# Score matmul contraction in the attention maxima stage split into three 32-row partition slices

A Trainium2 kernel in Tile, reviewed for correctness before it was run.

## The reference

~~~python
import numpy as np
import jax
import jax.numpy as jnp
def _softmax(x, axis=-1):
    return jax.nn.softmax(x, axis=axis)
def _gelu(x):
    return jax.nn.gelu(x, approximate=True)
def _silu(x):
    return jax.nn.silu(x)
def _sigmoid(x):
    return jax.nn.sigmoid(x)
def _layernorm(x, axis=-1, eps=1e-05):
    m = jnp.mean(x, axis=axis, keepdims=True)
    v = jnp.var(x, axis=axis, keepdims=True)
    return (x - m) / jnp.sqrt(v + eps)
def _scatter_add(tgt, idx, src, axis=0):
    return tgt.at[idx].add(src)
def _segment_sum(src, seg, n):
    return jax.ops.segment_sum(src, seg, n)
kernel_name = 'mk_sandwich_d1_jaxref_r4_da796e'
def setup_inputs(seed: int=0):
    np.random.seed(seed)
    _w = jnp.asarray
    def _L0_attn_setup():
        import jax, jax.numpy as jnp
        import numpy as np
        N_HEAD = 16
        N_EMBED = 512
        N_BLOCK = 512
        THETA = 10000.0
        def _rope_cos_sin(n_head, head_dim):
            freqs = THETA ** (-(jnp.arange(0, head_dim, 2, dtype=jnp.float32) / head_dim))
            t = jnp.arange(n_head, dtype=jnp.float32)
            ang = jnp.outer(t, freqs)
            return (jnp.cos(ang)[None, :, None, :], jnp.sin(ang)[None, :, None, :])
        def _apply_rope(x, cos, sin):
            B, H, T, hd = x.shape
            xp = x.reshape(B, H, T, hd // 2, 2)
            a, b = (xp[..., 0], xp[..., 1])
            out = jnp.stack([a * cos - b * sin, a * sin + b * cos], axis=-1)
            return out.reshape(B, H, T, hd)
        key = jax.random.key(seed)
        ks = jax.random.split(key, 5)
        E = N_EMBED
        x = jax.random.normal(ks[0], (2, 512, E), dtype=jnp.float32)
        s = 1.0 / np.sqrt(E)
        w_attn = jax.random.normal(ks[1], (E, 3 * E), dtype=jnp.float32) * s
        b_attn = jnp.zeros((3 * E,), dtype=jnp.float32)
        w_proj = jax.random.normal(ks[2], (E, E), dtype=jnp.float32) * s
        b_proj = jnp.zeros((E,), dtype=jnp.float32)
        return {'x': x, 'w_attn': w_attn, 'b_attn': b_attn, 'w_proj': w_proj, 'b_proj': b_proj}
    _L0_attn_in = _L0_attn_setup()
    def _L0_ffn_setup():
        import jax, jax.numpy as jnp
        import numpy as np
        EPS = 1e-06
        Q_B = 128.0
        def layer_norm(x):
            mean = jnp.mean(x, axis=-1, keepdims=True)
            var = jnp.var(x, axis=-1, keepdims=True)
            return (x - mean) / jnp.sqrt(var + EPS)
        def absmax_quant(x):
            gamma = jnp.max(jnp.abs(x), axis=-1, keepdims=True)
            x_hat = jnp.clip(x * Q_B / gamma, -Q_B + EPS, Q_B - EPS)
            return x_hat * gamma / Q_B
        def ternarize_weights(w):
            gamma = jnp.mean(jnp.abs(w))
            return jnp.sign(jnp.round(w / (gamma + EPS))) * gamma
        def bitlinear(x, w):
            xn = layer_norm(x)
            x_hat = xn + jax.lax.stop_gradient(absmax_quant(xn) - xn)
            w_hat = w + jax.lax.stop_gradient(ternarize_weights(w) - w)
            return jnp.einsum('bsd,od->bso', x_hat, w_hat)
        key = jax.random.key(seed)
        k1, k2, k3 = jax.random.split(key, 3)
        B, S, D = (4, 512, 512)
        x = jax.random.normal(k1, (B, S, D), dtype=jnp.float32)
        w_fc = jax.random.normal(k2, (4 * D, D), dtype=jnp.float32) / np.sqrt(D)
        w_proj = jax.random.normal(k3, (D, 4 * D), dtype=jnp.float32) / np.sqrt(4 * D)
        return {'x': x, 'w_fc': w_fc, 'w_proj': w_proj}
    _L0_ffn_in = _L0_ffn_setup()
    _d = {'L0_attn_x': _L0_attn_in['x'], 'L0_attn_w_attn': _L0_attn_in['w_attn'], 'L0_attn_b_attn': _L0_attn_in['b_attn'], 'L0_attn_w_proj': _L0_attn_in['w_proj'], 'L0_attn_b_proj': _L0_attn_in['b_proj'], 'L0_ffn_w_fc': _L0_ffn_in['w_fc'], 'L0_ffn_w_proj': _L0_ffn_in['w_proj']}
    _x0 = _d['L0_attn_x']
    _d['L0_attn_x'] = jax.random.normal(jax.random.fold_in(jax.random.key(seed), 1), (8, 512, 512), dtype=_x0.dtype)
    del _x0
    return _d
def reference(L0_attn_x, L0_attn_w_attn, L0_attn_b_attn, L0_attn_w_proj, L0_attn_b_proj, L0_ffn_w_fc, L0_ffn_w_proj):
    def _L0_attn_ref(x, w_attn, b_attn, w_proj, b_proj):
        import jax, jax.numpy as jnp
        import numpy as np
        N_HEAD = 16
        N_EMBED = 512
        N_BLOCK = 512
        THETA = 10000.0
        def _rope_cos_sin(n_head, head_dim):
            freqs = THETA ** (-(jnp.arange(0, head_dim, 2, dtype=jnp.float32) / head_dim))
            t = jnp.arange(n_head, dtype=jnp.float32)
            ang = jnp.outer(t, freqs)
            return (jnp.cos(ang)[None, :, None, :], jnp.sin(ang)[None, :, None, :])
        def _apply_rope(x, cos, sin):
            B, H, T, hd = x.shape
            xp = x.reshape(B, H, T, hd // 2, 2)
            a, b = (xp[..., 0], xp[..., 1])
            out = jnp.stack([a * cos - b * sin, a * sin + b * cos], axis=-1)
            return out.reshape(B, H, T, hd)
        B, T, E = x.shape
        H = N_HEAD
        hd = E // H
        qkv = x @ w_attn + b_attn
        q, k, v = jnp.split(qkv, 3, axis=-1)
        q = q.reshape(B, T, H, hd).transpose(0, 2, 1, 3)
        k = k.reshape(B, T, H, hd).transpose(0, 2, 1, 3)
        v = v.reshape(B, T, H, hd).transpose(0, 2, 1, 3)
        cos, sin = _rope_cos_sin(H, hd)
        q = _apply_rope(q, cos, sin)
        k = _apply_rope(k, cos, sin)
        scores = jnp.einsum('bhtd,bhsd->bhts', q, k)
        causal = jnp.tril(jnp.ones((T, T), dtype=bool))
        scores = jnp.where(causal[None, None], scores, jnp.float32(-jnp.inf))
        attn = jax.nn.softmax(scores, axis=-1) * E ** (-0.5)
        o = jnp.einsum('bhts,bhsd->bhtd', attn, v)
        o = o.transpose(0, 2, 1, 3).reshape(B, T, E)
        return o @ w_proj + b_proj
    def _L0_ffn_ref(x, w_fc, w_proj):
        import jax, jax.numpy as jnp
        import numpy as np
        EPS = 1e-06
        Q_B = 128.0
        def layer_norm(x):
            mean = jnp.mean(x, axis=-1, keepdims=True)
            var = jnp.var(x, axis=-1, keepdims=True)
            return (x - mean) / jnp.sqrt(var + EPS)
        def absmax_quant(x):
            gamma = jnp.max(jnp.abs(x), axis=-1, keepdims=True)
            x_hat = jnp.clip(x * Q_B / gamma, -Q_B + EPS, Q_B - EPS)
            return x_hat * gamma / Q_B
        def ternarize_weights(w):
            gamma = jnp.mean(jnp.abs(w))
            return jnp.sign(jnp.round(w / (gamma + EPS))) * gamma
        def bitlinear(x, w):
            xn = layer_norm(x)
            x_hat = xn + jax.lax.stop_gradient(absmax_quant(xn) - xn)
            w_hat = w + jax.lax.stop_gradient(ternarize_weights(w) - w)
            return jnp.einsum('bsd,od->bso', x_hat, w_hat)
        h = bitlinear(x, w_fc)
        h = jax.nn.gelu(h, approximate=False)
        return bitlinear(h, w_proj)
    x = L0_attn_x
    x = x + _layernorm(_L0_attn_ref(_layernorm(x, axis=-1), L0_attn_w_attn, L0_attn_b_attn, L0_attn_w_proj, L0_attn_b_proj), axis=-1)
    x = x + _layernorm(_L0_ffn_ref(_layernorm(x, axis=-1), L0_ffn_w_fc, L0_ffn_w_proj), axis=-1)
    return x
_drawn_inputs = setup_inputs
def setup_inputs(seed=0):
    import zlib
    import numpy as np
    out = dict(_drawn_inputs(seed))
    spreads = {'L0_attn_b_attn': (0.0, 0.1), 'L0_attn_b_proj': (0.0, 0.1)}
    factors = {}
    for name, (base, spread) in spreads.items():
        noise = np.random.default_rng([zlib.crc32(name.encode()), seed]).standard_normal(out[name].shape)
        drawn = base * np.exp(spread * noise) if base else spread * noise
        out[name] = jnp.asarray(drawn.astype(out[name].dtype))
    for name, factor in factors.items():
        out[name] = (out[name] * factor).astype(out[name].dtype)
    return out
~~~

## The kernel before

This version passed the check below.

~~~python
from contextlib import ExitStack
from itertools import chain
import concourse.bass as bass
import concourse.tile as tile
from concourse import mybir
from concourse.bass import ts
from concourse.masks import make_causal_mask, make_identity
from concourse._compat import with_exitstack
F32 = mybir.dt.float32
F16 = mybir.dt.float16
BF16 = mybir.dt.bfloat16
I32 = mybir.dt.int32
AF = mybir.ActivationFunctionType
ALU = mybir.AluOpType
AX = mybir.AxisListType
PSUM = bass.MemoryType.PSUM
P = 128
N_HEAD = 16
HD = 32
THETA = 10000.0
EPS_LN = 1e-5
EPS_BIT = 1e-6
Q_B = 128.0
Q_S = 32768.0
MASKED = -float(2.0**126)
X_S = 2.0
V_S = 2.0**5
EXP_SHIFT = 5.5
KR = 3 * HD
ORDER = """
tnNtNNNBBNNnNnTNtNNTwtNtwNBnBNHNNNwNBBNBHBRBTNTNNRtNNBNtTtTRHtJTBHNRRHTHJRNJHNtRJTJNRwBtHRtHwNHt
NYRNYTTYHtHJtTBNTHQHTtTIBQTJJtJQHQwYtYQYJQJJBYQwHtQHnHQHJBJJQQQHJJJHQYQJwYHBQHDQwBHHQHJDtQVVKYSH
YVSVStYSASAJVVSJVJtSJnJAtSJASASVNYQASKAQASSVNAQVAQVSAQRNVAQSYSQHSHQJQQDVAQVQSYAVQVASVASVSAQYAVnD
KAWVQSSVAtAQJAnNASAQAQVARWYQWVQKSSQVAYQAVSQVSSVAStSVAYQWAQSASYQWAWAAVVSQAVQNNSWNADQSASNSVYDNAQtN
ASSAADNKWASASNAWAnSNKWSASWAWSWNYAWAAWNSASSNASSWASYSASYAGAASNRSWASDWAAWtAWSAANSnAASGNrSWSWNWVGSAS
VSAAWWWKWARSYAStWASAAASAAWSQAAAQSVGYVSAVYAQSSKWVQSWAQWVAQtASGSNQAWSWSAQSSQAASAAWWSAQVAGVQVQSRSWQ
SYWQASQAADYNSDQSAQSAVWQKAAQQSQVQYWASSASKAtWAVVAWSAWSAQSQRAQAQWYGWSSASDVASQWDAGQSAQSASSWQAGAQWAAW
AQSWtQQSAQSAnrAWYSWKAVVQAYWWASSSQQANSVWQStQVQrWSGYAANGQQAAGQVSAAWQSSVQSDAVASASQAQSWDYWASAPAPPPAn
VSPWWPASSAVSAVVADVSKSWAVFVAWSSVNAWAWWPVFAWSNDSNFVAASAASNWSWNSNWSPSFANSANGSAAGASFPWANASNFAWAWKANS
NAANAPPSSASWWASPWSANPVSAPnSKWASAYXASNXKPAXrFFSAASAPXnSFYNANPAVXXXAXFAFXWSQSQFXFFSWWQSSQZAWSAQQWA
WSASASAAAAQArSQQVQWSXANSXQQSXSAZSDAVAZXAPAXXXYXXZXPSSPWAWSASSPPSGAWAZPAWAZAASVKGZGQZSSQQQQDWVAWZ
ASQSQSVSQZVQZWAQGVPVSQZAAASWQSVAWKVSAWQAQSAASDWQZAVDAQWASKSNNFAWQQVKFSQWZQASSWGVSFGVAQQZAQGQWASC
ZWQASASZWAWQAASSAQSCWASZAWAWFAWSWQQAWCQFCWZFZWASWFSZDVGSCZAVVSAGSCFACSAVSAAZVCSSKCAVSAGWVACVWSSV
AAZVSACVAZVPPPACWPWZSPDSrSASZSWVAQPAZVASWAFQSQAnSQAWNVZAQSWNWAWSKNXSXWAANAANQZVFnSNPXNZSCWNCAWSA
WCZSASSFASGGAFZPXAFAPSSANFSANAASAPSNPCAAAFXXXCXZSVXNAVXWSNZSWAWKWWSACWZFNSCSAWSSDWSCZAWAAASAWWWW
VNDSVACCZSNVWVSVVVASZCVASAVAZSZVCZAZKSASSVAVVZAVSAQASZAQQFQAKAQQQQZWASAFQSWQnWCWSAFQCPAWPSQAAFPS
PWZFrNZPSASCPZACSCXSAAFXZXCASZQSXQSAFNAAFQXAAXAXXFXXQSCFZSCQSZFZAZCZZZXCZXZDZXXCFXQPXZPZCPCSPZCX
ZFDGZGSFASXGXACXPrZWCSAZSASSKASCZCSSCAAFZACAPCWAWSZSCNACWCGZWFWZAAWASASQCSWQAGQCQZQASSQAQSQQZFQS
WCGSGQWWVADWASAQWAWWVWFQKWWWArAZWWAVZQSWQZADQVSGPSQGVZXAAVGSASAKSXZZAVAXZSFXAQPASSVSAVPSSAFAZAXX
PFXAPXCFXZXSZPVZKACFSVASZAZZFFZSVCSDCSACPZAAnSAVSVCZASSCWAVNZSCZASVCQQCAWASZCZZZCWQAWASAQCFQWWQQ
SQSWAZPSQZZPSCADSAPrSWFAZSAWAAPSQPWAWKCAWAWSFASWCSXSXnAQXAPNAASANNXXFXXCSASFGNXXXQSCVAKFZASNSWSW
GDNCWWAAZFNASWASDCVASSAZWACSCAZWZWAWWASZWWWXnAZWVXFAKZZSSVSXZXNCZZSVAZSAVACNKVZVNASACANXFXCXXXPP
PNCANSZZZSAPXSSCSSZACCPAZAFWVSSVACAZSCVFCWNCCWAZNNCWAArAZSWSSVXXZXCXZAZAAVAZCSAZCSVQVVQSnPPNQASQ
ZPZAQNPAPrSGFAQSFWCGGQAWAXQXWZWQZAFXAQPSSXSFXWQQFZXQWZCPSCSSFQADAFZQAQSWZAQAZNSCASZCWQWSCCAFASZD
FAGKSACCGQCZWZAQSWACSSWCAQWGKQASWAWQSQSSZZQAAAASZSQGVQWQXZDXZWWWFWVQZAAAWZCWSFQXCWXAQSQAGGZSANFV
XXFVGXFAQSSAQZXFXVZZFQQXVZSDVASSrPSASZAPVVKSZPSAPVPAZSVVASZVAAAKnVZCFAVCZCZCDDZCSWAWZZWSWSFWWnPA
ZAZVAACSCCSWACKSSZSCAXASPCSAZAAXCXASASPrAPXAPSAXPXSFSXAZZPSFXXQSAXCKSAQQAQSSQAFSQASZQAQSQWSnAQAW
WZWWASAWNWCANZCZAQASAGCSWZZSNWCSCFZQSCANGAZWNZAVWWSWNZAVCNAADSWWSCNSAWCADAXFCXWAWASFZSNWWZXVXSVA
CCAVNAZNAVANWSPPSVSNVPFPXSCFSCSCPXAKZXAAZAZKAFSAXVSSNNSNSrXASACAWVAACFWZVWSCAVXZSCWSCASSAZAPVSVC
VFVZSZAASWCSAnZAQQAQCAQXXFSQAZXQAWSZFASZFAZXPZCPFCZPZCXXZXGGPrFGXZPZSXAZFSXQZSFQQQQWAPSAASFCACSA
QCZSSZSANCASCAADZWCCWZAZDSWZCWGASCCQWZWWFKAWAZWQAWQASQGQCSAZQSSZAQWQQFGZCQSGSQAWQSAQSWQVQSAWAQFA
AKWDAXSAWSWWNWQVWZQXAQSWAVZGQSQVFQAGZSSSSDGASAVQVAQKAZXXAASPZCAANSPSrSNnSVPVASPFAAAAXnXZDXFPXVWQ
WWWPXSWFWSVWAAFQSFSXQAVAQVKQSSZAADFSVQVSAVVQZASQSQSWWZAAASQNWZCQCZANAAASQWZSSNZFZWCWZDSANWCASACZ
CCZGZSASNACACASSCPSAZKCASXZCNSCXAnNFAPAXAZZXNXCNXXCSXZNXFWCNPSWSDAAWKWXANSWZSANAASPCFAANZSNFCnSW
CNGSCZWFCrAWWAAXZCWSWPCAWXSSAWCQXZAWZQQZQQKPZQQQQAAZQSSQSQSAVVZSAQSVACAAAQZASVSSQSSVAVVCQAVFQSXP
ZAQAAZPZFPXXNSXVSZZPZAXNXAKXPCWVSAFAFZWSVCZCCSCZSAZVSCDZAAFZQFASZCCrSQSQAZZAXQXCWFZCWDSZQXQZWCPQ
PPCPKDXGrPGASQQQFAAWAXGPCZAQXGFXWQZXCFNAFSNXPZXSAQQSQZSSSQSFZKCAACSSSZACCCZCACWADWSAQZASZZQWASWW
KQAZCCSFAQZAWQZZAWCZSSAGSQWVZGVQWAWSWWGWVZAVZWWWCSQAAVSCASWrWWAWZFWQSAVSAGAnVQVSGFQSQQQVZGAVSPAA
ZVPPVPZPFAASSVPSAVSnASFVVVSVANAASFAASNVAXXNASAASXAFXSNNANSnXKNXXXXSXNZNASSAZSNCAAACVSAWWWNSWSAWW
ASPWANSWPSWADZPWFWWWZCWAAACSZZGANPSZSACDZZNCNZSCNGASPSSASKXAAXAASZACASACZZQAQZQWSQZSQAZCQCXWAXAW
CQWCAWWAWSSSFCSASFAACSAACASSSCKQSDSFAAACSCAAAXXDXCXXXCZWASCWASCWSWSAWSSWQAQSCZSAVSAWZVrAAAKXZQXA
VCSXQSAPAVZPSFAPSSKPZPPFFAAVFVSrVCASVXASVSVZQSVVZAQSAPAQSAADFZAFZQVWQQZVZXWZWXAXXXZQZZSFWZWQQXQX
VZAZVSSCAQCZZACCSCQZWAZFXPZCCZCZXAZZFSZSCDXFAFCPCPAZFFPXGXZFDSZSXQXFGAXXCZQACSQrZPZQSCGCZCZAWCQC
CWSZZZCCWZPQZZSWQAZFWAZWWCQKQDCZWGACAZSSSWWQFWSWZQAWQAQGDQFCWSGAAKQAQSXQZAWSSQQASXSFASSAQAXSAArA
FSQACSCAAQAQXXXWZXXZAXFSWQGWAFFSAWXVSWFKAVSFWSZWSCAZGCSAGSAVVGZCASCWSSAAVZSZVZCCVCVAFSADPASAZAPZ
XASZAPCAKPXKZWPZCAWWPWASVWCSWVZDVPSZXAZSASPSCFDFVZPXAAXXFPXXSZVPAZSXVZSCFXAZCACSVrSZASZAZCFCFVSW
ZZCCFKCZACZPZSPASACZAWSSPZAASCAPZAXZACWCPXZXXACrXXZXXZAPZFXWWXSPSSPCAKWSZPWSACSZASZZSZAASAACSSCS
SASAFCCWASCWAAAZGSFAZWWCWZWFAPSASCAGWWWWSWFZWCSZGWAPFWAAFZSXSGSAXAAASZXCZAAASXCASASACFXZFXGSFXSA
XXZPCCWZXZACASSZCSWSWASrWZASWAAAASSCKAWAZSWCSZSZAWCWAAWFAWPAZZGSSWZWACZWGSSCAZACASSXSZXXSCAFZAZA
AFGSXAWASFASAAAAZXWCWWWWWXFXXZZXZCXZGXXZCXXCWWCZZWZZZZWrWWCZFWZZGFZGFCCCCCXXGCZFCXFZPZXZCCZXCPXP
PZXFZPPZXFZZXZPCZCFCPFCPPFXZXrZCZXPFCZXFZFPZCCZCXPFPZFCPXZCCXZXXCPCCFCZFXCZFZCrPZZCZZZPFZCFCPXCZ
ZZZXXPFXZXCZXXPFPFXZCCFZXZZPXXZFXZCXZrXCCZXCXZPFZZZZZCZFCFCZXFZZZXZFFXZZFZCZZXFZXZCXZXXZCXCZZCXZ
ZXZCCZZCZCXFXZZCZCXZCZZCZZCCZZXXXZZCXZXCZZXZCCXCCCZZZZCCZZZZCZZCZZCZCZCZCCZCCCCCCCCZCCCCCCCCCCCC
CCCCCCC
"""
@with_exitstack
def block_kernel(
    ctx: ExitStack,
    tc: tile.TileContext,
    x: bass.AP,
    w_attn: bass.AP,
    b_cols: bass.AP,
    w_proj: bass.AP,
    b_proj: bass.AP,
    w_fcT: bass.AP,
    w_outT: bass.AP,
    rope: bass.AP,
    rope_cols: bass.AP,
    out: bass.AP,
):
    nc = tc.nc
    B, T, E = x.shape
    FF = w_fcT.shape[1]
    NT = T // P
    NE = E // P
    NF = FF // P
    NG = N_HEAD // 4
    NPAIR = N_HEAD // 2
    const = ctx.enter_context(tc.tile_pool(name="const", bufs=1))
    x1p = ctx.enter_context(tc.tile_pool(name="x1p", bufs=5))
    act1 = ctx.enter_context(tc.tile_pool(name="act1", bufs=1))
    srcp = ctx.enter_context(tc.tile_pool(name="srcp", bufs=2))
    hp_ = ctx.enter_context(tc.tile_pool(name="hp", bufs=2))
    pp = ctx.enter_context(tc.tile_pool(name="pp", bufs=2))
    rowp = ctx.enter_context(tc.tile_pool(name="rowp", bufs=4))
    tp = ctx.enter_context(tc.tile_pool(name="tp", bufs=2))
    small = ctx.enter_context(tc.tile_pool(name="small", bufs=2))
    dram = ctx.enter_context(tc.tile_pool(name="dram", bufs=3, space=bass.MemoryType.DRAM))
    ps_sc = ctx.enter_context(tc.tile_pool(name="ps_sc", bufs=3, space=PSUM))
    ps_mm = ctx.enter_context(tc.tile_pool(name="ps_mm", bufs=2, space=PSUM))
    def row_tile():
        return rowp.tile([P, 512], F32, tag="row", name="row")
    def mm_tile():
        return ps_mm.tile([P, 512], F32, tag="mm", name="mm")
    def sc_tile():
        return ps_sc.tile([P, 2, 512], F32, tag="sc", name="sc")
    def tiny(n=1, name="tiny"):
        many = {"bufs": 4} if name in ("fsc", "hsc") else {}
        return small.tile([P, n], F32, tag=f"{name}{n}", name=name, **many)
    ident_h = const.tile([P, P], F16)
    make_identity(nc, ident_h)
    ident_b = const.tile([P, P], BF16)
    make_identity(nc, ident_b)
    mask_b = const.tile([P, P], BF16)
    make_causal_mask(nc, mask_b, mask_val=MASKED)
    ones = const.tile([P, P], F32)
    nc.gpsimd.memset(ones, 1.0)
    ones_b = const.tile([P, P], BF16)
    nc.gpsimd.memset(ones_b, 1.0)
    mhalf = const.tile([P, 1], F32)
    nc.gpsimd.memset(mhalf, -0.5)
    def inv_sqrt(dst, var, eps, times=1.0):
        nc.gpsimd.tensor_scalar(dst, var, eps, times**-2, ALU.add, ALU.mult)
        nc.gpsimd.tensor_tensor(dst, dst, mhalf, ALU.pow)
    def stats(name, *rows):
        st = small.tile([P, 4, 6], F32, tag=f"st{name}", name="st")
        mv = tiny(2, f"mv{name}")
        for j, r in enumerate(rows):
            nc.vector.bn_stats(st[:, j, :], r)
        nc.vector.bn_aggr(mv, st[:, : len(rows), :])
        return mv
    def power_below(dst, src):
        nc.vector.tensor_scalar(
            dst.bitcast(I32), src.bitcast(I32), 0x7F800000, None, ALU.bitwise_and
        )
    def root_power(dst, src):
        nc.vector.tensor_scalar(
            dst.bitcast(I32),
            src.bitcast(I32),
            0x7F000000,
            1,
            ALU.bitwise_and,
            ALU.logical_shift_right,
        )
    bcol = const.tile([P, 5 * NE], F32)
    rcol = const.tile([P, 4 * NE], F32)
    bqk = const.tile([P, 2 * NG], F32)
    cs = x1p.tile([P, 2, E // 2], F32, tag="x1", name="cs")
    def qk_biases():
        n = 2 * NE
        t = tiny(n, "bt")
        nc.vector.tensor_tensor(bqk, bcol[:, 0:n], rcol[:, 0:n], ALU.mult)
        nc.vector.tensor_tensor(t, bcol[:, n : 2 * n], rcol[:, n : 2 * n], ALU.mult)
        nc.vector.tensor_tensor(bqk, bqk, t, ALU.add)
        yield
    def rotate(dst, w, c, s, eng):
        wv = w.rearrange("p s (f two) -> p s f two", two=2)
        dv = dst.rearrange("p s (f two) -> p s f two", two=2)
        a, bb = wv[:, :, :, 0], wv[:, :, :, 1]
        shape = [P, w.shape[1], w.shape[2] // 2]
        c, s = (t[:, None, :].to_broadcast(shape) for t in (c, s))
        for n, (x1, x2, op) in enumerate(((c, s, ALU.subtract), (s, c, ALU.add))):
            t = pp.tile([P, 2, *shape[1:]], F32, tag="p", name="rope")
            eng.tensor_tensor(t[:, 0], a, x1, ALU.mult)
            eng.tensor_tensor(t[:, 1], bb, x2, ALU.mult)
            eng.tensor_tensor(dv[:, :, :, n], t[:, 0], t[:, 1], op)
    wr = w_attn.rearrange("(c p) f -> p c f", p=P)
    wqk = {
        (s, g): const.tile([P, 2, E], F16, tag=f"w{'qk'[s]}{g}", name="wqk")
        for s in range(2)
        for g in range(NG)
    }
    qk_top = const.tile([P, 2 * NG], F32)
    e_scale = const.tile([P, NG], F32)
    def load_qk(s, g):
        w = x1p.tile([P, NE, P], F32, tag="x1", name="wraw")
        nc.sync.dma_start(out=w, in_=wr[:, :, s * E + g * P : s * E + (g + 1) * P])
        wraws[s, g] = w
        yield
    wraws = {}
    def make_qk_weights(s, g):
        w = wraws.pop((s, g))
        n = s * NG + g
        sq = tp.tile([P, NE, P], BF16, tag="q", name="sq", bufs=2)
        nc.scalar.activation(
            sq.rearrange("p c f -> p (c f)"), w.rearrange("p c f -> p (c f)"), AF.Square
        )
        yield
        b2 = tiny(name=f"b2{s}")
        nc.vector.tensor_tensor(b2, bqk[:, n : n + 1], bqk[:, n : n + 1], ALU.mult)
        yield
        ps = mm_tile()
        for k in range(NE):
            nc.tensor.matmul(ps[:, 0:P], ones_b, sq[:, k, :], start=(k == 0), stop=(k == NE - 1))
        nc.tensor.matmul(ps[:, P : P + 1], ones, b2, start=True, stop=True)
        yield
        rot = x1p.tile([P, NE, P], F32, tag="x1", name="rot")
        at = slice(g * P // 2, (g + 1) * P // 2)
        rotate(rot, w, cs[:, 0, at], cs[:, 1, at], nc.gpsimd if s else nc.vector)
        rot = rot.rearrange("p c f -> p (c f)")
        yield
        top, sc = tiny(name=f"wtop{s}"), tiny(name=f"wsc{s}")
        nc.vector.tensor_reduce(top, ps[:, 0:P], AX.X, ALU.max)
        nc.vector.scalar_tensor_tensor(
            top, top, 2.0 * E, ps[:, P : P + 1], ALU.mult, ALU.add
        )
        nc.vector.tensor_scalar(top, top, 2.02, 2.0**-60, ALU.mult, ALU.max)
        root_power(top, top)
        nc.vector.reciprocal(sc, top)
        nc.vector.tensor_scalar(sc, sc, 2.0 ** (12 - 65) / X_S, None, ALU.mult)
        yield
        hi, lo = (wqk[s, g][:, h, :] for h in range(2))
        nc.scalar.activation(hi, rot, AF.Copy, scale=sc)
        yield
        nc.vector.scalar_tensor_tensor(lo, rot, sc, hi, ALU.mult, ALU.subtract)
        nc.vector.tensor_scalar(qk_top[:, n : n + 1], top, 2.0 ** (65 - 12), None, ALU.mult)
        nc.vector.tensor_scalar(
            bqk[:, n : n + 1], bqk[:, n : n + 1], sc, X_S, ALU.mult, ALU.mult
        )
        if s:
            nc.vector.tensor_tensor(
                e_scale[:, g : g + 1], qk_top[:, g : g + 1], qk_top[:, n : n + 1], ALU.mult
            )
        yield
    vinv = const.tile([P, NE], F32)
    wv = [const.tile([P, NE, E], F16, tag=f"wv{h}", name="wv") for h in range(2)]
    def make_v_weights():
        raw = hp_.tile([P, NE, E], F32, tag="h", name="wvraw")
        nc.sync.dma_start(out=raw, in_=wr[:, :, 2 * E : 3 * E])
        yield
        tot = sc_tile()[:, 0]
        for k in range(NE):
            sq = tp.tile([P, E], BF16, tag="qT4", name="sq", bufs=2)
            nc.scalar.activation(sq, raw[:, k, :], AF.Square)
            yield
            nc.tensor.matmul(tot, ones_b, sq, start=(k == 0), stop=(k == NE - 1))
            yield
        vs = rowp.tile([P, E], F32, tag="row", name="vs")
        ex = rowp.tile([P, E], F32, tag="row", name="ex")
        nc.vector.tensor_scalar(vs, tot, float(E) * 1.01, 2.0**-100, ALU.mult, ALU.max)
        root_power(ex, vs)
        nc.vector.tensor_scalar(
            vs.bitcast(I32), ex.bitcast(I32), 0x7F800000, None, ALU.bitwise_xor
        )
        nc.vector.tensor_scalar(vs, vs, 2.0 ** (14 - 66) * V_S, None, ALU.mult)
        nc.vector.tensor_scalar(ex, ex, 2.0 ** (65 - 14), None, ALU.mult)
        yield
        for half in range(2):
            at = slice(half * 256, (half + 1) * 256)
            w = raw[:, :, at]
            nc.gpsimd.tensor_tensor(w, w, vs[:, None, at].to_broadcast([P, NE, 256]), ALU.mult)
            yield
            nc.scalar.copy(wv[0][:, :, at], w)
            yield
            nc.gpsimd.tensor_tensor(wv[1][:, :, at], w, wv[0][:, :, at], ALU.subtract)
            yield
        vi = sc_tile()[:, 0]
        for k in range(NE):
            nc.tensor.matmul(
                vi[:, k : k + 1], ex[0:1, ts(k, P)], ones[0:1, 0:1], start=True, stop=True
            )
        yield
        nc.vector.tensor_copy(vinv, vi[:, :NE])
        yield
    bp_bc = const.tile([P, E], F32)
    wp = [const.tile([P, NE, E], F16, tag=f"wp{h}", name="wp") for h in range(2)]
    p_scale = const.tile([P, 1], F32)
    def make_proj_weights():
        raw = hp_.tile([P, NE, E], F32, tag="h", name="wpraw")
        nc.sync.dma_start(out=raw, in_=w_proj.rearrange("(c p) f -> p c f", p=P))
        nc.sync.dma_start(out=bp_bc, in_=b_proj.partition_broadcast(P))
        yield
        add = mm_tile()
        for k in range(NE):
            bv = tp.tile([P, P], F32, tag="qT4", name="bv", bufs=2)
            nc.vector.tensor_scalar(
                bv, ones, bcol[:, 4 * NE + k : 4 * NE + k + 1], None, ALU.mult
            )
            yield
            nc.tensor.matmul(add, bv, raw[:, k, :], start=(k == 0), stop=(k == NE - 1))
            yield
        nc.vector.scalar_tensor_tensor(bp_bc, add, float(E) ** -0.5, bp_bc, ALU.mult, ALU.add)
        yield
        for k in range(NE):
            nc.gpsimd.tensor_scalar(
                raw[:, k, :], raw[:, k, :], vinv[:, k : k + 1], 1.0, ALU.mult, ALU.mult
            )
        yield
        top, sc, m = tiny(name="ptop"), tiny(name="psc"), tiny(name="pm")
        nc.vector.tensor_reduce(
            m, raw.rearrange("p k f -> p (k f)"), AX.X, ALU.max, apply_absolute_value=True
        )
        yield
        tot = mm_tile()[:, 0:1]
        nc.tensor.matmul(tot, ones, m, start=True, stop=True)
        yield
        nc.vector.tensor_scalar(top, tot, 2.0**-34, None, ALU.max)
        power_below(top, top)
        nc.vector.reciprocal(sc, top)
        nc.vector.tensor_scalar(sc, sc, 2.0**14, None, ALU.mult)
        nc.vector.tensor_scalar(p_scale, top, float(E) ** -0.5 * 2.0**-14, None, ALU.mult)
        yield
        nc.scalar.activation(wp[0], raw, AF.Copy, scale=sc)
        yield
        nc.vector.scalar_tensor_tensor(wp[1], raw, sc, wp[0], ALU.mult, ALU.subtract)
        yield
    wfc = const.tile([P, NE, FF], mybir.dt.float8e4)
    wout = const.tile([P, NF, E], mybir.dt.float8e4)
    gqs, thr = {}, {}
    pcs = {}
    def piece(w, i):
        f = w.shape[2]
        if f > 1024:
            c, f0 = divmod(i * 1024, f)
            return w[:, c : c + 1, f0 : f0 + 1024]
        return w[:, i * 1024 // f : (i + 1) * 1024 // f, :]
    def load_piece(n, i, again):
        src = piece((w_fcT, w_outT)[n].rearrange("(c p) f -> p c f", p=P), i)
        t = pcs[n, i, again] = tp.tile(list(src.shape), F32, tag="qT8", name="tw", bufs=4)
        nc.sync.dma_start(out=t, in_=src)
        yield
    tsums = [const.tile([P, NF // 2], F32, tag=f"tsum{n}", name="tsum") for n in range(2)]
    def magnitude(n, i):
        t = pcs.pop((n, i, 0))
        nc.scalar.activation(t, t, AF.Abs, accum_out=tsums[n][:, i : i + 1])
        yield
    def thresholds(n):
        rows = const.tile([P, 1], F32, tag=f"tps{n}", name="tps")
        nc.vector.tensor_reduce(rows, tsums[n], AX.X, ALU.add)
        yield
        tot = mm_tile()
        nc.tensor.matmul(tot[:, 0:1], ones, rows, start=True, stop=True)
        yield
        inv_n = 1.0 / (E * FF)
        half = const.tile([P, 1], F32, tag=f"thalf{n}", name="thalf")
        nhalf = const.tile([P, 1], F32, tag=f"tnhalf{n}", name="tnhalf")
        gq = const.tile([P, 1], F32, tag=f"tgq{n}", name="tgq")
        nc.vector.tensor_scalar(half, tot[:, 0:1], inv_n, EPS_BIT, ALU.mult, ALU.add)
        nc.vector.tensor_scalar(half, half, 0.5, None, ALU.mult)
        nc.vector.tensor_scalar(nhalf, half, -1.0, None, ALU.mult)
        nc.vector.tensor_scalar(gq, tot[:, 0:1], inv_n, 1.0 / Q_S, ALU.mult, ALU.mult)
        gqs[n], thr[n] = gq, (half, nhalf)
        yield
    def ternarize(n, i):
        dst = piece((wfc, wout)[n], i)
        t = pcs.pop((n, i, 1))
        half, nhalf = thr[n]
        neg = tp.tile(list(dst.shape), BF16, tag="q", name="neg", bufs=2)
        nc.gpsimd.tensor_scalar(neg, t, nhalf, None, ALU.is_lt)
        yield
        nc.vector.scalar_tensor_tensor(
            dst, t, half, neg, ALU.is_gt, ALU.subtract, saturate=False
        )
        yield
    NST = 3
    stacks = [const.tile([KR, 2, 2 * T], F16, tag=f"st{n}", name="st") for n in range(NST)]
    vts = [
        const.tile([P, N_HEAD // 2, 2 * HD + 1], F16, tag=f"vt{n}", name="vt") for n in range(2 * NT)
    ]
    def fill_constants():
        for t in vts:
            nc.gpsimd.memset(t[:, :, HD : HD + 1], 1.0)
        yield
    xrows, xTs, srcs, spreads, scores, probs, ons, oTs, xres, x1s, ff = ({} for _ in range(11))
    def load_x(b, c):
        t = xrows[b, c] = row_tile()
        nc.sync.dma_start(out=t, in_=x[b, ts(c, P), :])
        yield
    def prepare_x(b, c):
        xn = xrows.pop((b, c))
        mv = stats("n", xn)
        yield
        r, nm = tiny(name="nr"), tiny(name="nn")
        inv_sqrt(r, mv[:, 1:2], EPS_LN, X_S)
        nc.gpsimd.tensor_scalar(nm, mv[:, 0:1], -1.0, None, ALU.mult)
        nc.gpsimd.tensor_scalar(xn, xn, nm, r, ALU.add, ALU.mult)
        yield
        q = yield from halves(xn)
        if c == 0:
            xTs[b] = act1.tile([P, NT, 2, NE, P], F16, tag="xT", name="xT")
        if b:
            transpose(xTs[b][:, c], q)
            yield
        else:
            for h in range(2):
                ps = ps_mm.tile([P, NE, P], F16, tag="mm", name="xTp")
                for k in range(NE):
                    nc.tensor.transpose(ps[:, k, :], q[:, h, ts(k, P)], ident_h)
                yield
                (nc.vector.tensor_copy if h else nc.scalar.copy)(xTs[b][:, c, h], ps)
                yield
    def transpose(dst, q):
        nc.sync.dma_start_transpose(
            out=dst.rearrange("p h k q -> p (h k) q"), in_=q.rearrange("p h f -> p (h f)")
        )
    def halves(rows):
        q = tp.tile([P, 2, rows.shape[1]], F16, tag="hT", name="hT", bufs=2)
        nc.scalar.copy(q[:, 0], rows)
        yield
        nc.gpsimd.tensor_tensor(q[:, 1], rows, q[:, 0], ALU.subtract)
        yield
        return q
    PASSES = ((0, 0), (1, 0), (0, 1))
    def values(b, half, c):
        xT = xTs[b]
        vt = vts[half * NT + c]
        ps = mm_tile()
        n = 0
        for hw, hx in PASSES:
            for k in range(NE):
                nc.tensor.matmul(
                    ps[:, :256],
                    xT[:, c, hx, k, :],
                    wv[hw][:, k, half * 256 : (half + 1) * 256],
                    start=(n == 0),
                    stop=(n == 3 * NE - 1),
                )
                n += 1
                if n % 6 == 0:
                    yield
        v = ps[:, :256].rearrange("p (h d) -> p h d", d=HD)
        hi = vt[:, :, 0:HD]
        back = 1.0 / (X_S * V_S)
        nc.scalar.activation(hi, v, AF.Copy, scale=back)
        yield
        nc.vector.scalar_tensor_tensor(
            vt[:, :, HD + 1 : 2 * HD + 1], v, back, hi, ALU.mult, ALU.subtract
        )
        yield
    def queries_keys(b, g):
        xT = xTs[b]
        src = srcp.tile([P, 4, T], F16, tag="src", name="src")
        srcs[b, g] = src
        for s in range(2):
            w = wqk[s, g].rearrange("p h (k f) -> p h k f", f=P)
            ps = mm_tile()
            n = 0
            for hw, hx in PASSES:
                for k in range(NE):
                    nc.tensor.matmul(
                        ps,
                        w[:, hw, k, :],
                        xT[:, :, hx, k, :],
                        start=(n == 0),
                        stop=(n == 3 * NE - 1),
                    )
                    n += 1
                    if n % 3 == 0:
                        yield
            bias = bqk[:, s * NG + g : s * NG + g + 1]
            hi, lo = (src[:, 3 * s, :], src[:, 2 - s, :])
            nc.scalar.activation(hi, ps, AF.Identity, bias=bias)
            yield
            nc.vector.scalar_tensor_tensor(lo, ps, bias, hi, ALU.add, ALU.subtract)
            yield
    def spread(b, g):
        src = srcs.pop((b, g))
        d = spreads[b, g] = dram.tile([P, 3, 2, T], F16, tag="d", name="d")
        nc.sync.dma_start(out=d[:, 0:2], in_=src.rearrange("p (n s) t -> p n s t", s=2))
        yield
        nc.sync.dma_start(out=d[:, 2], in_=src[:, 0:4:3, :])
        yield
    def stack(u):
        b, p = divmod(u, NPAIR)
        rows = slice(p % 2 * 2 * HD, (p % 2 + 1) * 2 * HD)
        nc.sync.dma_start(
            out=stacks[u % NST],
            in_=spreads[b, p // 2][rows].rearrange("(j f) n s t -> (f n) j (s t)", j=2),
        )
        yield
    def maxima(u):
        st = stacks[u % NST]
        g = u % NPAIR // 2
        nm = small.tile([P, NT, 2], F32, tag="nmax", name="nmax")
        for i in range(NT):
            n = (i + 1) * P
            sc = sc_tile()
            scores[u, i] = sc[:, :, :n], nm[:, i, :]
            for j in range(2):
                nc.tensor.matmul(
                    sc[:, j, :n],
                    st[:, j, ts(i, P)],
                    st[:, j, T : T + n],
                    start=True,
                    stop=False,
                )
                nc.tensor.matmul(sc[:, j, ts(i, P)], ident_b, mask_b, start=False, stop=True)
            yield
            nc.vector.tensor_reduce(nm[:, i, :], sc[:, :, :n], AX.X, ALU.max, negate=True)
            yield
            (nc.gpsimd if 0 else nc.vector).tensor_scalar(
                nm[:, i, :], nm[:, i, :], e_scale[:, g : g + 1], EXP_SHIFT, ALU.mult, ALU.add
            )
            yield
    PARTS = (0, 0, 0, 1)
    STARTS = (0, 1, 3, 0)
    BLOCKS = (6, 4)
    def probabilities(u):
        g = u % NPAIR // 2
        LOE = "pppp"
        for i in range(NT):
            part = PARTS[i]
            if STARTS[i] == 0:
                shape = [P, 2, 2, BLOCKS[part] * P]
                q = pp.tile(shape, F16, tag=f"ph{part}", name="ph", bufs=1)
            sc, add = scores.pop((u, i))
            p = pp.tile(list(sc.shape), F32, tag="p", name="p")
            for j in range(2):
                nc.scalar.activation(
                    p[:, j, :],
                    sc[:, j, :],
                    AF.Exp,
                    bias=add[:, j : j + 1],
                    scale=e_scale[:, g : g + 1],
                )
            yield
            hi, lo = (q[:, h, :, STARTS[i] * P : (STARTS[i] + i + 1) * P] for h in range(2))
            nc.scalar.copy(hi, p)
            yield
            (nc.gpsimd if LOE[i] == "p" else nc.vector).tensor_tensor(lo, p, hi, ALU.subtract)
            yield
            if STARTS[i] + i + 1 == BLOCKS[part]:
                shape = [P, 2, 2, BLOCKS[part], P]
                probs[u, part] = pp.tile(shape, F16, tag=f"pT{part}", name="pT", bufs=2)
                transpose(
                    probs[u, part].rearrange("p h j k q -> p h (j k) q"),
                    q.rearrange("p h j f -> p h (j f)"),
                )
                yield
    def weighted(u):
        b, p = divmod(u, NPAIR)
        vt = vts[p // 4 * NT : (p // 4 + 1) * NT]
        W1 = HD + 1
        o = sc_tile()
        oo = o[:, :, : NT * 2 * W1].rearrange("p j (i f) -> p j i f", f=2 * W1)
        ov = o[:, :, : NT * 2 * W1].rearrange("p j (i a f) -> p j i a f", a=2, f=W1)
        for j in range(2):
            h = (2 * p + j) % 8
            for i in range(NT):
                blocks = [(c, half, 2 - half) for half in range(2) for c in range(i + 1)]
                for n, (c, half, m) in enumerate(blocks):
                    width = m * HD + 1
                    nc.tensor.matmul(
                        oo[:, j, i, :width],
                        probs[u, PARTS[i]][:, half, j, STARTS[i] + c, :],
                        vt[c][:, h, :width],
                        start=(n == 0),
                        stop=(n == len(blocks) - 1),
                    )
                if i > 0:
                    yield
        if p % 2 == 0:
            ons[b, p // 2] = act1.tile([P, NT, P], F32, tag="on", name="on")
        on = ons[b, p // 2]
        rs = small.tile([P, 2, NT], F32, tag="rs", name="rs")
        nc.vector.reciprocal(rs, ov[:, :, :, 0, HD])
        os_ = small.tile([P, 2, NT, HD], F32, tag="os", name="os", bufs=2)
        nc.vector.tensor_reduce(
            os_, ov[:, :, :, :, :HD].rearrange("p j i a d -> p j i d a"), AX.X, ALU.add
        )
        h = 2 * p % 4 * HD
        nc.vector.tensor_tensor(
            on[:, :, h : h + 2 * HD].rearrange("p i (j d) -> p j i d", j=2),
            os_,
            rs[:, :, :, None].to_broadcast([P, 2, NT, HD]),
            ALU.mult,
        )
        yield
    def gather(b, g):
        on = ons.pop((b, g))
        q = yield from halves(on.rearrange("p i f -> p (i f)"))
        oTs[b, g] = act1.tile([P, 2, NT, P], F16, tag=f"oT{g}", name="oT")
        transpose(oTs[b, g], q)
        yield
    def norm_coeffs(name, mv, scale=None):
        nm, r = tiny(name=f"{name}n"), tiny(name=f"{name}r")
        nc.gpsimd.tensor_scalar(nm, mv[:, 0:1], -1.0, None, ALU.mult)
        if scale is None:
            inv_sqrt(r, mv[:, 1:2], EPS_LN)
        else:
            nc.gpsimd.tensor_scalar(r, mv[:, 1:2], scale, scale, ALU.mult, ALU.mult)
            inv_sqrt(r, r, EPS_LN)
            nc.gpsimd.tensor_scalar(r, r, scale, None, ALU.mult)
        return nm, r
    def load_residual(b, i):
        t = xres[b, i] = x1p.tile([P, E], F32, tag="x1", name="x1")
        nc.sync.dma_start(out=t, in_=x[b, ts(i, P), :])
        yield
    def project(b, i):
        ps = mm_tile()
        n = 0
        for hw, ho in PASSES:
            for k in range(NE):
                nc.tensor.matmul(
                    ps,
                    oTs[b, k][:, ho, i, :],
                    wp[hw][:, k, :],
                    start=(n == 0),
                    stop=(n == 3 * NE - 1),
                )
                n += 1
                if n % 3 == 0:
                    yield
        y = row_tile()
        nc.vector.scalar_tensor_tensor(y, ps, p_scale, bp_bc, ALU.mult, ALU.add)
        mv = stats("p", y)
        yield
        nm, r = norm_coeffs("p", mv)
        nc.gpsimd.tensor_scalar(y, y, nm, r, ALU.add, ALU.mult)
        x1 = x1s[b, i] = xres.pop((b, i))
        nc.gpsimd.tensor_tensor(x1, x1, y, ALU.add)
        yield
    def scale_of(name, top):
        s = tiny(name=f"{name}qs")
        nc.vector.reciprocal(s, top)
        nc.vector.tensor_scalar(s, s, Q_S, None, ALU.mult)
        return s
    def quantised_T(rows, s, qT):
        n = rows.shape[1] // P
        nc.vector.tensor_scalar(rows, rows, s, Q_S, ALU.mult, ALU.min)
        yield
        q = tp.tile([P, 2, n * P], F16, tag="q", name="q", bufs=2)
        nc.scalar.copy(q[:, 0], rows)
        yield
        nc.vector.scalar_tensor_tensor(q[:, 1], rows, -Q_S, q[:, 0], ALU.max, ALU.subtract)
        yield
        t = tp.tile([P, 2, n, P], F16, tag=f"qT{n}", name="qT", bufs=2 if n == NE else 4)
        qT.append(t)
        transpose(t, q)
        yield
    def ff_front(b, c):
        x1 = x1s[b, c]
        qT, sc = ff[b, c] = [], tiny(name="fsc")
        mv = stats("f", x1)
        nm = tiny(name="fnm")
        nc.vector.tensor_scalar(nm, mv[:, 0:1], -1.0, None, ALU.mult)
        yield
        xs = row_tile()
        nc.gpsimd.tensor_scalar(xs, x1, nm, 1.0, ALU.add, ALU.mult)
        yield
        top = tiny(name="ftop")
        nc.vector.tensor_reduce(top, xs, AX.X, ALU.max, apply_absolute_value=True)
        s = scale_of("f", top)
        yield from quantised_T(xs, s, qT)
        r = tiny(name="fr")
        nc.gpsimd.tensor_scalar(
            r, mv[:, 1:2], 1.0 + EPS_BIT, EPS_BIT * EPS_LN, ALU.mult, ALU.add
        )
        nc.gpsimd.tensor_tensor(r, r, mhalf, ALU.pow)
        nc.gpsimd.tensor_scalar(sc, top, r, gqs[0], ALU.mult, ALU.mult)
        yield
    def ff_expand(b, c):
        xsT, xsc = ff.pop((b, c))
        h = hp_.tile([P, FF], F32, tag="h", name="h")
        hsum = tiny(2, "hsum")
        ff[b, c] = [[], []], tiny(name="hsc"), h, hsum
        for o2 in range(2):
            ps = sc_tile()
            for o1 in range(2):
                o = 2 * o2 + o1
                for n in range(2 * NE):
                    nc.tensor.matmul(
                        ps[:, o1, :],
                        xsT[0][:, n // NE, n % NE, :],
                        wfc[:, n % NE, ts(o, 512)],
                        start=(n == 0),
                        stop=(n == 2 * NE - 1),
                    )
                    if n % 4 == 3:
                        yield
            nc.scalar.activation(
                h[:, ts(o2, 1024)],
                ps.rearrange("p a f -> p (a f)"),
                AF.Gelu,
                scale=xsc,
                accum_out=hsum[:, o2 : o2 + 1],
            )
            yield
    def ff_quantise(b, c):
        hTs, sc, h, hsum = ff[b, c]
        nm = tiny(name="hnm")
        nc.vector.tensor_scalar(nm, hsum[:, 0:1], hsum[:, 1:2], -1.0 / FF, ALU.add, ALU.mult)
        yield
        hsq, htop = tiny(2, "hsq"), tiny(2, "htop")
        for o2 in range(2):
            hh = h[:, ts(o2, 1024)]
            nc.gpsimd.tensor_scalar(hh, hh, nm, 1.0, ALU.add, ALU.mult)
            yield
            nc.vector.tensor_reduce(
                htop[:, o2 : o2 + 1], hh, AX.X, ALU.max, apply_absolute_value=True
            )
            yield
            junk = tp.tile([P, 1024], BF16, tag="q", name="junk", bufs=2)
            nc.scalar.activation(junk, hh, AF.Square, accum_out=hsq[:, o2 : o2 + 1])
            yield
        top = tiny(name="htop1")
        nc.vector.tensor_reduce(top, htop, AX.X, ALU.max)
        s = scale_of("h", top)
        yield
        for o2 in range(2):
            yield from quantised_T(h[:, ts(o2, 1024)], s, hTs[o2])
        r = tiny(name="hr")
        nc.gpsimd.tensor_scalar(r, hsq[:, 0:1], hsq[:, 1:2], 1.0 / FF, ALU.add, ALU.mult)
        inv_sqrt(r, r, EPS_BIT)
        nc.gpsimd.tensor_scalar(sc, top, r, gqs[1], ALU.mult, ALU.mult)
        yield
    def ff_contract(b, c):
        hTs, sc, *_ = ff.pop((b, c))
        ps = mm_tile()
        n = 0
        for o2, hT in enumerate(hTs):
            for half in range(2):
                for k in range(NF // 2):
                    nc.tensor.matmul(
                        ps,
                        hT[0][:, half, k, :],
                        wout[:, o2 * NF // 2 + k, :],
                        start=(n == 0),
                        stop=(n == 2 * NF - 1),
                    )
                    n += 1
                    if n % 4 == 0:
                        yield
        mv = stats("c", ps)
        yield
        nm, r = norm_coeffs("c", mv, sc)
        yield
        y = row_tile()
        nc.vector.tensor_scalar(y, ps, nm, r, ALU.add, ALU.mult)
        yield
        nc.gpsimd.tensor_tensor(y, y, x1s.pop((b, c)), ALU.add)
        yield
        nc.sync.dma_start(out=out[b, ts(c, P), :], in_=y)
        yield
    def load_ropes():
        nc.sync.dma_start(
            out=cs.rearrange("p a f -> p (a f)"),
            in_=rope.rearrange("a f -> (a f)").partition_broadcast(P),
        )
        nc.sync.dma_start(out=bcol, in_=b_cols)
        nc.sync.dma_start(out=rcol, in_=rope_cols)
        yield
    BT = [(b, c) for b in range(B) for c in range(NT)]
    BG = [(b, g) for b in range(B) for g in range(NG)]
    US = range(B * NPAIR)
    SG = [(s, g) for g in range(NG) for s in range(2)]
    PIECES = [(n, i) for n in range(2) for i in range(NF // 2)]
    streams = {
        "n": (load_x(b, c) for b, c in BT),
        "N": (prepare_x(b, c) for b, c in BT),
        "w": chain([load_ropes()], (load_qk(s, g) for s, g in SG)),
        "H": chain([qk_biases()], (make_qk_weights(0, g) for g in range(NG))),
        "J": (make_qk_weights(1, g) for g in range(NG)),
        "I": iter([fill_constants()]),
        "B": iter([make_v_weights()]),
        "R": iter([make_proj_weights()]),
        "t": (load_piece(n, i, again) for again in range(2) for n, i in PIECES),
        "T": (magnitude(n, i) for n, i in PIECES),
        "Y": chain((thresholds(n) for n in range(2)), (ternarize(n, i) for n, i in PIECES)),
        "Q": (queries_keys(b, g) for b, g in BG),
        "D": (spread(b, g) for b, g in BG),
        "K": (stack(u) for u in US),
        "V": (values(b, h, c) for b in range(B) for h in range(2) for c in range(NT)),
        "S": (maxima(u) for u in US),
        "A": (probabilities(u) for u in US),
        "W": (weighted(u) for u in US),
        "G": (gather(b, g) for b, g in BG),
        "r": (load_residual(b, c) for b, c in BT),
        "P": (project(b, c) for b, c in BT),
        "F": (ff_front(b, c) for b, c in BT),
        "X": (ff_expand(b, c) for b, c in BT),
        "Z": (ff_quantise(b, c) for b, c in BT),
        "C": (ff_contract(b, c) for b, c in BT),
    }
    traced = nc.cur_bb.bb.instructions
    last = {}
    pinned = [len(traced)]
    def pin():
        for i in traced[pinned[0] :]:
            if i.engine in last:
                tc.add_manual_dep(
                    i,
                    last[i.engine],
                    mybir.DependencyInfo(
                        mybir.DependencyClass.NoSync, mybir.DependencyReason.DATA
                    ),
                    reason="order",
                )
            last[i.engine] = i.name
        pinned[0] = len(traced)
    current = {k: None for k in streams}
    def step(k):
        while True:
            if current[k] is None:
                current[k] = next(streams[k], None)
                if current[k] is None:
                    return False
            n0 = len(traced)
            for _ in current[k]:
                pin()
                return True
            assert len(traced) == n0, k
            current[k] = None
    for k in "".join(ORDER.split()):
        step(k)
    for k in streams:
        assert not step(k), f"left of {k}"
def kernel(
    L0_attn_x,
    L0_attn_w_attn,
    L0_attn_b_attn,
    L0_attn_w_proj,
    L0_attn_b_proj,
    L0_ffn_w_fc,
    L0_ffn_w_proj,
):
    import concourse.bacc as bacc
    import numpy as np
    from concourse.bass_utils import run_bass_kernel_spmd
    freqs = np.float32(THETA) ** -(np.arange(0, HD, 2, dtype=np.float32) / np.float32(HD))
    angles = np.outer(np.arange(N_HEAD, dtype=np.float32), freqs).reshape(-1)
    rope = np.stack([np.cos(angles), np.sin(angles)]).astype(np.float32)
    per_column = np.repeat(rope, 2, axis=1)
    per_column[1, 0::2] *= -1
    rope_cols = np.concatenate(
        [np.tile(t.reshape(-1, P).T, (1, 2)) for t in per_column], axis=1
    )
    cols = np.asarray(L0_attn_b_attn).reshape(-1, P).T
    n_qk = cols.shape[1] // 3 * 2
    swapped = cols[:, :n_qk].reshape(P // 2, 2, n_qk)[:, ::-1].reshape(P, n_qk)
    b_cols = np.concatenate([cols[:, :n_qk], swapped, cols[:, n_qk:]], axis=1)
    given = {
        "x": np.asarray(L0_attn_x),
        "w_attn": np.asarray(L0_attn_w_attn),
        "b_cols": b_cols,
        "w_proj": np.asarray(L0_attn_w_proj),
        "b_proj": np.asarray(L0_attn_b_proj),
        "w_fcT": np.asarray(L0_ffn_w_fc).T,
        "w_outT": np.asarray(L0_ffn_w_proj).T,
        "rope": rope,
        "rope_cols": rope_cols,
    }
    nc = bacc.Bacc("TRN2", target_bir_lowering=False, num_devices=1)
    arrays, args = {}, []
    for name, a in given.items():
        a = np.ascontiguousarray(a)
        arrays[f"in_{name}"] = a
        args.append(
            nc.dram_tensor(
                f"in_{name}", a.shape, mybir.dt.from_np(a.dtype), kind="ExternalInput"
            ).ap()
        )
    args.append(nc.dram_tensor("out", given["x"].shape, F32, kind="ExternalOutput").ap())
    with tile.TileContext(nc, schedule_with_timeline_sim=True) as tc:
        block_kernel(tc, *args)
    r = run_bass_kernel_spmd(nc, [arrays], core_ids=[0])
    return r.results[0]["out"]
~~~

## The change

The score product in `maxima` contracts over 96 stacked rows: 32 head features times three half-precision passes. The change issues that contraction as three 32-row matmuls on partitions 0–31, 32–63 and 64–95, each using its own strip of the PE array. The three accumulate into the same score columns, with `start` on the first only, and the causal mask matmul still closes the group. The scores should be the same sums as before, up to fp32 addition order.

~~~diff
--- before.py
+++ after.py
@@ -496,15 +496,17 @@
             n = (i + 1) * P
             sc = sc_tile()
             scores[u, i] = sc[:, :, :n], nm[:, i, :]
             for j in range(2):
-                nc.tensor.matmul(
-                    sc[:, j, :n],
-                    st[:, j, ts(i, P)],
-                    st[:, j, T : T + n],
-                    start=True,
-                    stop=False,
-                )
+                for kk in range(3):
+                    kr = slice(kk * 32, kk * 32 + 32)
+                    nc.tensor.matmul(
+                        sc[:, j, :n],
+                        st[kr, j, ts(i, P)],
+                        st[kr, j, T : T + n],
+                        start=(kk == 0),
+                        stop=False,
+                    )
                 nc.tensor.matmul(sc[:, j, ts(i, P)], ident_b, mask_b, start=False, stop=True)
             yield
             nc.vector.tensor_reduce(nm[:, i, :], sc[:, :, :n], AX.X, ALU.max, negate=True)
             yield
~~~

## The check

The check is the build for the chip, then a run in the instruction-level simulator with its race detector on. The run must end, and the outputs must be finite and agree with the reference within bounds. The ways it can end:

A. it passes
B. a data race: two accesses to the same memory (SBUF, PSUM or DRAM) that nothing orders, a PSUM bank conflict among them
C. a semaphore race: a wait that different increments can meet, or an increment or clear that is not ordered with a wait and can change what the wait sees
D. deadlock or hang: instructions wait on each other for ever, whether the build finds the cycle, the simulator stops, or the run times out
E. NaN or inf turns up in an output or on the way
F. wrong values: finite, but they differ from the reference by more than the check allows
G. a read of memory that was never written or still holds another tile's data, or an access out of bounds
H. the build refuses the kernel: no space, an operand or instruction that the hardware rules do not allow, or a check of the builder such as low-precision accumulation
I. the chip stops the program with an error

## The review, before the run

**Arithmetic.** `KR = 3 * HD = 96`, and `kr` covers 0–31, 32–63 and 64–95, so every stacked row is used once. `stack` lays rows out as `(f n)`, so a 32-row slice mixes features and passes. That is harmless, because the result is a plain sum over all 96 rows. Both operands take the same `kr`, so their partitions match. Only the fp32 addition order changes. Safe.

**Accumulation flags.** `start=(kk == 0)` clears the written-bits of the bank once per `j`. Slices 1 and 2 and the mask matmul use `start=False`, and only the mask matmul has `stop=True`. In program order, slice 0 overwrites columns `:n`, the next two add, and the mask adds on `ts(i, P)`, which lies inside `:n`. Every column read by `tensor_reduce` was written. Safe.

**Banks.** `sc_tile` is `[P, 2, 512]` F32, which is 4096 bytes or two banks; `j` selects the bank. Three such buffers plus two `mm` buffers make 8 banks, unchanged. `n` is at most 512, so each matmul stays inside one bank.

**Operand rules.** Start partitions 0, 32 and 64 are legal row-tile positions, and 96 is not used. The output starts at partition 0 with M=128. Operands stay F16 and the output stays F32. A builder refusal looks unlikely, though a check on accumulating across row positions is conceivable.

**Stack buffers.** `stacks[u % NST]` is written by the `K` DMA and read by PE. All three slices read after the same DMA wait. The DMA three units later must wait for PE's last read, and matmuls finish in program order. Safe.

**Order and slots.** The change adds no `yield`, so `ORDER` and the counts in `step` are unaffected. `pin()` chains the extra matmuls on PE in trace order. No new tile is allocated and the release of `sc` still follows `probabilities`. A new deadlock has no source.

**Engine against engine on PSUM.** `tensor_reduce` and the `Exp` activation read `sc` behind tracked dependencies, as before.

**PE against PE on PSUM: the place to trust least.** Previously one 96-row matmul was followed by a 128-row mask matmul. Their row groups overlap, so the array could not run them side by side. Now slices 0, 1 and 2 occupy disjoint row groups while all three write `sc[:, j, :n]`, meaning the same bank, quadrants and addresses.

The Trainium skill, "TensorE: Matmul & The Clock Gate", says matmuls in distinct row groups run concurrently, starting about 4 ns apart. For `n = 512` a warm stream lasts about 213 ns, so slices 0 and 1 overlap for roughly 209 ns. At `n = 128` the stream is still about 53 ns.

The Trainium skill, "PSUM — Partial Sum Buffer", says different row tiles may not access one PSUM bank at the same time and that software must order them. It reports a collision error from four columns per matmul upward and silently wrong sums at one or two. Here `n` is at least 128.

Nothing in the code orders the slices beyond issue order. `pin()` adds `DependencyClass.NoSync`, which fixes trace order but makes no instruction wait for another's completion. The three calls follow one another with no `yield` and no intervening instruction. In-order start and finish does not help, because the slices overlap between those points.

There are 64 units × 4 row blocks × 2 heads = 512 such groups. The first is u=0, i=0, j=0, slice 0 against slice 1. No other matmul in the kernel uses a nonzero row position: the one-row matmuls in `make_v_weights` all start at partition 0. The passing earlier version is therefore no precedent.

The framework's bank tracking could close this only if it put a completion wait between two PE instructions, and nothing shown establishes that. If the simulator treats PE as strictly serial, the values come out right and the version passes. That is the main alternative.

Chances: A 0.26, B 0.59, C 0.01, D 0.01, E 0.01, F 0.03, G 0.01, H 0.05, I 0.03.

Forecast: B.

## The result

The version failed with a data race.

~~~text
PsumBankConflict: PSUM bank conflict (core 0): PE WRITE(sc_693) and the earlier PE WRITE(sc_693) both use PSUM bank 2, partitions 0-31, and nothing orders them: the earlier instruction is PE instruction #243 and engine PE is only synchronized with PE instructions through #208. PSUM collision: two Tensor Engine matmuls from different row tiles (stationary operands at SBUF partitions 0 and 32, tiling mode 32x128) write the same PSUM bank quadrant (partitions 0-127 and 0-127) without ordering. The PE array runs different row tiles of one tiling mode concurrently; on trn2 this is NRT error 1004 (PSUM_COLLISION) at 4 or more fp32 columns per matmul and silently wrong sums at 1-2 columns. Order the two with a semaphore wait, or put them on different banks. (neuron-cc's scheduler fences such pairs, in a pass concourse does not run; Tile serializes the accesses to each PSUM bank.)
Prior Instruction I-694 :  PE Matmult out=[dt.float32@sc_693_set:[[1024, 128], [1, 128]]] in=[dt.float16@st_136_set+512:[[2048, 32], [1, 128]], dt.float16@st_136_set:[[2048, 32], [1, 128]]] start_tensor_calc=True stop_tensor_calc=False tile_size=(32, 128) tile_position=(0, 0) ldweights=False 
Current Instruction I-695 :  PE Matmult out=[dt.float32@sc_693_set:[[1024, 128], [1, 128]]] in=[dt.float16@st_136_set+66048:[[2048, 32], [1, 128]], dt.float16@st_136_set+65536:[[2048, 32], [1, 128]]] start_tensor_calc=False stop_tensor_calc=False tile_size=(32, 128) tile_position=(32, 0) ldweights=False 
~~~

## Why

The fault is in the new loop of `maxima`. `kr = slice(kk * 32, kk * 32 + 32)` cuts both operands at partitions 0, 32 and 64, while every slice writes the same output, `sc[:, j, :n]`. A matmul's row position in the array follows the start partition of its operands. The three slices therefore sit in three different row tiles of the array and write one bank. Before the change, one matmul contracted all 96 rows, and no such pair existed.

The printed instructions confirm this. One row of `st` holds 2 × 2 × 512 = 2048 elements, which is the partition step `[2048, 32]` in the message. The earlier instruction, I-694, reads offsets +512 and 0: the key part at `T` = 512 and the query part, both with `j` = 0 and starting at partition 0. It has `start_tensor_calc=True` and `tile_position=(0, 0)`.

The current instruction, I-695, reads +66048 and +65536. Since 65536 = 32 × 2048, it starts at partition 32, with `start_tensor_calc=False` and `tile_position=(32, 0)`. Both have `tile_size=(32, 128)` and write the same 128 columns of `sc_693`. They are thus `kk` = 0 and `kk` = 1 with `j` = 0. The 128 columns mean `n` = 128, hence `i` = 0. The message does not say which unit `u` this is.

The checker then looks for an order between the two. The earlier write is PE instruction #243, and PE is "only synchronized with PE instructions through #208", so no wait covers #243. Issue order does not count here, because the message says the array "runs different row tiles of one tiling mode concurrently". `pin()` does not help either: it adds `DependencyClass.NoSync` edges, which fix the sequence and make nobody wait.

The message adds that Tile serialises the accesses to each PSUM bank. For this pair of PE instructions no such wait was present. The evidence does not show why.

The accumulation flags are not the cause. Taken one after another, the slices overwrite, add and add, and the mask matmul then closes the group. The coverage of the 96 rows, the `stacks` buffers, the `sc` slots and `ORDER` have nothing to do with the fault.

No repair is shown. The smallest one is to restore the single matmul over `st[:, j, ts(i, P)]` and `st[:, j, T : T + n]`. That removes the cause rather than silencing the check, because no two row tiles then share a bank. It gives back the version before the change, which passed the check; no separate run of a repair is shown.

Two other repairs follow from the message and are not run. A semaphore wait on completion between consecutive slices would order them, at the price of the overlap. Separate banks for the slices would need room that is not there: three `sc` buffers of two banks and two `mm` buffers of one already take all 8. The partial sums would also have to be added afterwards.

The run stopped at this pair, so it does not show whether the slice at partition 64 or the mask matmul would also be reported. By the same rule the slice at partition 64 conflicts with the one at 32. The mask matmul contracts over 128 rows and is not a row tile of that mode.

## On a chip

Yes, this would do harm on a chip. The Trainium skill, "PSUM — Partial Sum Buffer", reports as measured that two matmuls from different row tiles of one tiling mode writing one bank and quadrant raise error 1004 at four or more fp32 columns, and these write at least 128; the tool's message says the same. This kernel itself was not run on a chip.

## The review in hindsight

The review chose B and named the cause. The deciding step was to read the start partitions 0, 32 and 64 as three disjoint row groups and set that against the shared output: "slices 0, 1 and 2 occupy disjoint row groups while all three write `sc[:, j, :n]`". It then rejected the two comforting arguments. It noted that `pin()` adds only `NoSync` edges, and that in-order start and finish leaves an overlap in between.

It also checked that no other matmul in the kernel uses a nonzero row position, so the earlier pass was no evidence for the new form. The point it left open, whether the framework would put a wait between two PE instructions, was the right one to leave open. The message settles it for this pair: PE was synchronised only through #208. No real flaw shows in the argument.

## What to carry to other kernels

When a contraction is split into slices that start at different 32-row partitions, each slice becomes its own row tile of the PE array, and slices that accumulate into one PSUM bank may overlap. Check the start partition of the operands of every pair of matmuls that write one bank and quadrant. For a pair in different row tiles of one tiling mode that write one bank and quadrant, issue order and ordering edges without a wait are not enough: look for a completion wait or an explicit drain, different banks, or a single matmul over all the rows.
